# A change to a kernel

A Trainium2 kernel in raw Bass. Each change is traced through the code before it is run; then its result is given, and at the end why.

## The inputs

From the reference program:

~~~python
kernel_name = 'mk_sandwich_d1_jaxref_r8_37dac5'
~~~

The reference program's inputs, by name, type and shape:

~~~text
L0_attn_x: float32 [2, 1024, 128]
L0_attn_gamma_in: float32 [128]
L0_attn_Wq: float32 [128, 1024]
L0_attn_Wk: float32 [128, 1024]
L0_attn_Wv: float32 [128, 1024]
L0_attn_gnn_w: float32 [2, 64, 64]
L0_attn_gnn_b: float32 [2, 64]
L0_attn_lin_w: float32 [64, 64]
L0_attn_lin_b: float32 [64]
L0_attn_Wo: float32 [1024, 128]
L0_attn_gamma_out: float32 [128]
L0_ffn_wqkv: float32 [2, 128, 1536]
L0_ffn_q_scale: float32 [2, 64]
L0_ffn_k_scale: float32 [2, 64]
L0_ffn_wo: float32 [2, 512, 128]
L0_ffn_ln_g: float32 [2, 128]
L0_ffn_ln_b: float32 [2, 128]
L0_ffn_w1: float32 [2, 128, 682]
L0_ffn_b1: float32 [2, 682]
L0_ffn_w2: float32 [2, 341, 128]
L0_ffn_b2: float32 [2, 128]
~~~

## The kernel

This version passes the check below. Parts that the changes do not touch are left out, as marked.

~~~python
from contextlib import ExitStack
import numpy as np
import concourse.bass as bass
from concourse import mybir
F32 = mybir.dt.float32
F32R = mybir.dt.float32r
BF16 = mybir.dt.bfloat16
ACT = mybir.ActivationFunctionType
ALU = mybir.AluOpType
AX = mybir.AxisListType
P = 128
NB, NT, DM = 2, 1024, 128
NBLK = NT // P
HA, DH = 16, 64
HB = 8
INNER = HB * DH
HID = 341
DEPTH = 2
EPS = 1e-5
BIG = float(2.0 ** 100)
class Eng:
    def __init__(self, sem):
        self.sem, self.n, self.ops, self.seen = sem, 0, [], {}
    def need(self, *marks):
        for m in marks:
            if m is not None and self.seen.get(id(m[0]), 0) < m[1]:
                self.seen[id(m[0])] = m[1]
                self.ops.append((m[0], m[1]))
    def do(self, fn, sig=True):
        if sig:
            self.n += 1
        self.ops.append((fn, sig))
        return (self.sem, self.n) if sig else None
    def dma(self, fn, sem, count):
        self.ops.append((fn, sem, count))
    def emit(self, eng):
        for op in self.ops:
            if len(op) == 3:
                op[0](eng).then_inc(op[1], 16)
            elif callable(op[0]):
                ins = op[0](eng)
                if op[1]:
                    ins.then_inc(self.sem, 1)
            else:
                eng.wait_ge(op[0], op[1])
def program(nc, I, OUT):
    with ExitStack() as ctx:
        cnt = [0]
        scope = [ctx]
        def sb(shape, dt=F32):
            cnt[0] += 1
            return scope[0].enter_context(nc.sbuf_tensor(f"t{cnt[0]}", shape, dt))
        def ar(n):
            return sb([P, n])[:, :]
        def sem(name):
            return ctx.enter_context(nc.semaphore(name))
        pe, dve, act, pool, sp = (Eng(sem("s_" + n)) for n in ("pe", "dve", "act", "pool", "sp"))
        PS = ctx.enter_context(nc.psum_tensor("PS", [P, 8 * 512], F32))
        bank_free = [[] for _ in range(8)]
        def bank(k, n=1):
            return PS[:, k * 512:(k + n) * 512]
        def own(k, n=1):
            for b in range(k, k + n):
                pe.need(*bank_free[b])
        def free(k, *marks):
            bank_free[k] = list(marks)
        nload = [0]
        def load(dst, src, after=()):
            s = sem(f"ld{nload[0]}")
            nload[0] += 1
            sp.need(*after)
            sp.dma(lambda e: e.dma_start(dst, src), s, 16)
            return (s, 16)
        x0 = sb([P, 16, DM])
        x_tiles = I["L0_attn_x"].rearrange("b (k p) d -> p (b k) d", p=P)
        m_x = load(x0[:], x_tiles)
        identF = sb([P, P])
# ... lines 78 to 83 left out
        identB = sb([P, P], BF16)
        half = sb([P, 16])
# ... lines 86 to 100 left out
        WO = ar(2048).rearrange("p (h d) -> p h d", h=HA)
        m_wo = load(WO[0:DH, :, :], I["L0_attn_Wo"].rearrange("(h e) n -> e h n", h=HA))
# ... lines 103 to 125 left out
        def layernorm(dst, src, m_src, ks=range(16), gam=None, m_gam=None, bet=None):
            ks = list(ks)
            a, z = ks[0], ks[-1] + 1
            for k in ks:
                dve.need(m_src(k))
                m = dve.do(lambda e, k=k: e.bn_stats(st6[:, k, :], src[:, k, :]))
            dve.need(m)
            for k in ks:
                m = dve.do(lambda e, k=k: e.bn_aggr(mv[:, k, :], st6[:, k, :]))
            dve.need(m)
            m = dve.do(lambda e: e.tensor_scalar(rs[:, a:z], mv[:, a:z, 1], EPS, None, ALU.add))
            pool.need(m, m_half)
            m = pool.do(lambda e: e.tensor_tensor(rs[:, a:z], rs[:, a:z], half[:, a:z], ALU.pow))
            dve.need(m, m_gam)
            out = {}
            for k in ks:
                out[k] = dve.do(lambda e, k=k: e.tensor_scalar(dst[:, k, :], src[:, k, :], mv[:, k, 0:1], rs[:, k:k + 1],
                                                               ALU.subtract, ALU.mult))
            for t, op in ((gam, ALU.mult), (bet, ALU.add)):
                if t is not None:
                    dve.need(out[ks[-1]])
                    m = dve.do(lambda e, t=t, op=op: e.tensor_tensor(dst[:, a:z, :], dst[:, a:z, :],
                                                                    t[:].unsqueeze(1).broadcast_to([P, z - a, DM]), op))
                    out = {k: m for k in ks}
            return out
# ... lines 151 to 231 left out
        t1 = ar(512).rearrange("p (k d) -> p k d", k=8)
# ... lines 233 to 264 left out
        S = [dict() for _ in range(NH)]
# ... lines 266 to 276 left out
        def proj(t):
# ... lines 278 to 281 left out
            for i, (which, T1, b0) in enumerate((("k", K1[r], 6), ("q", Q1[r], 2))):
                sc = 0.125 if which == "q" else 1.0
                for c in range(2):
                    bk = b0 + c
# ... lines 286 to 292 left out
                    mh = act.do(lambda e, T1=T1, sl=sl, bk=bk, sc=sc: e.activation(T1[:, sl], bank(bk), ACT.Copy, scale=sc))
# ... lines 294 to 309 left out
        def projv(t):
# ... lines 311 to 313 left out
            for c in range(2):
                bk = c
# ... lines 316 to 320 left out
                pv = bank(bk).rearrange("p (k d) -> p k d", k=4)
# ... lines 322 to 332 left out
        def smax(t, ib):
            r, s = t % R3, S[t]
            pe.need(s["ql"], s["kl"], m_cmB)
            if True:
                w = (ib + 1) * P
                b0 = 0 if ib >= 4 else ib % 2
                nb = 2 if ib >= 4 else 1
                own(b0, nb)
                for c in range(nb):
                    lo, hi = c * 512, min(w, (c + 1) * 512)
# ... lines 343 to 374 left out
        def av(t, k):
            r, s = t % R3, S[t]
            c, jb, i0, n, o = tiles[k]
            if jb == 0:
                own(4)
            pe.need(s["E"][k], s["vl"], s["va"])
            dst = bank(4)[0:66, i0 - c * 512:512]
            pe.do(lambda e: e.matmul(dst, VH[r][:, jb, :], Eh[:, o:o + n], start=(jb == 0), stop=False), False)
            pe.do(lambda e: e.matmul(dst, VL[r][:, jb, :], Eh[:, o:o + n], start=False, stop=False), False)
            mm = pe.do(lambda e: e.matmul(dst, VH[r][:, jb, :], El[:, o:o + n], start=False, stop=(jb == 4 * c + 3)))
            if jb == 4 * c + 3:
                act.need(mm, old(t - 1, ("g0", c)))
                s["rt", c] = act.do(lambda e: e.copy(RT[:, c * 512:(c + 1) * 512], bank(4)[0:66, :]))
                free(4, s["rt", c])
            s["av"] = mm
        def scores(t, k):
# ... lines 391 to 393 left out
            bk = 2 + k % 2
# ... lines 395 to 406 left out
            mh = act.do(lambda e: e.activation(Eh[:, o:o + n], bank(bk)[:, 0:n], ACT.Exp))
# ... lines 408 to 421 left out
        def graph1(t, c, b0):
# ... lines 423 to 431 left out
            pv = bank(b0, 2).rearrange("p (b x) -> p b x", b=2)[:, :, 0:260].rearrange("p b (k d) -> p b k d", k=2)
# ... lines 433 to 453 left out
            n4 = dve.do(lambda e: e.tensor_tensor(t1[:, ks, :], t1[:, ks, :], g[:, 3, ks].unsqueeze(2).broadcast_to([P, 4, DH]),
# ... lines 455 to 463 left out
        def feats(t, c):
# ... lines 465 to 470 left out
            a = act.do(lambda e: e.copy(F2[:, ks, 0:DH], fF[u][:, ks, :]))
            pool.need(s["ge1", c], old(t - 1, ("gl", c)))
            p = pool.do(lambda e: e.tensor_tensor(gf[:, ks, :], fF[u][:, ks, :], gZ[u][:, 1, ks].unsqueeze(2).broadcast_to([P, 4, DH]),
                                                  ALU.mult))
            dve.need(a, used)
            s["f2", c] = dve.do(lambda e: e.tensor_tensor(F2[:, ks, DH:P], fF[u][:, ks, :], f32(F2[:, ks, 0:DH]), ALU.subtract))
            def rest():
                act.need(p, old(t - 1, ("l2", c)))
                a2 = act.do(lambda e: e.copy(G2[:, ks, 0:DH], gf[:, ks, :]))
# ... lines 480 to 482 left out
        def graph2(t, k):
# ... lines 484 to 486 left out
            if jb == 0:
                own(5)
            dst = bank(5)[:, i0 - c * 512:512]
            pe.do(lambda e: e.matmul(dst, F2[:, jb, :], Eh[:, o:o + n], start=(jb == 0), stop=False), False)
            s.setdefault("l2t", {})[k] = pe.do(lambda e: e.matmul(dst, F2[:, jb, :], El[:, o:o + n], start=False, stop=False))
            if jb == 4 * c + 3:
# ... lines 493 to 497 left out
                s["rt2"] = act.do(lambda e: e.copy(RT2[:, c * 512:(c + 1) * 512], bank(5)))
                free(5, s["rt2"])
                s["l2", c] = mm
        def graph2b(t):
            u, s = t % 2, S[t]
            own(5)
# ... lines 504 to 509 left out
            fb = pool.do(lambda e: e.tensor_tensor(fB, fF[u], gb[:, 1:2, :].broadcast_to([P, 8, DH]), ALU.add))
            s["fuse"] = fb
            dve.need(mm, old(t - 1, "ge2"))
            p1 = dve.do(lambda e: e.tensor_tensor(t3, bank(5).rearrange("p (k d) -> p k d", k=8), bc(gZ[u][:, 3, :]), ALU.mult))
            free(5, p1)
            s["p1"] = p1
            dve.need(p1, fb)
            s["p2"] = dve.do(lambda e: e.tensor_tensor(t3, t3, fB, ALU.add))
        def gelu2(t):
            s = S[t]
            act.need(s["p2"], s["o1"])
            s["ge2"] = act.do(lambda e: e.activation(OF[t % 2][:, :, DH:P], t3, ACT.Gelu))
        def tail(t):
            b, h = divmod(t, HA)
            s = S[t]
            pe.need(s["ge2"], s["o1"])
            for c in range(2):
                own(6 + c)
                for k in range(4):
                    mm = pe.do(lambda e, c=c, k=k: e.transpose(bank(6 + c)[:, k * P:(k + 1) * P], OF[t % 2][:, 4 * c + k, :],
                                                               identF[:]), k == 3)
                act.need(mm, old(t - 1, "y"))
                a = act.do(lambda e, c=c: e.copy(OFT[:, c * 512:(c + 1) * 512], bank(6 + c)))
                free(6 + c, a)
            s["ofT"] = mm
            pe.need(a)
            for c in range(2):
                own(2 + c)
# ... lines 538 to 542 left out
                ks = slice(8 * b + 4 * c, 8 * b + 4 * c + 4)
                d = dve.do(lambda e, c=c, ks=ks: e.tensor_tensor(Y[:, ks, :], Y[:, ks, :],
                                                                 bank(2 + c).rearrange("p (k d) -> p k d", k=4), ALU.add))
                free(2 + c, d)
# ... lines 547 to 550 left out
        proj(0)()
# ... lines 552 to 556 left out
        for t in range(NH + 2):
# ... lines 558 to 562 left out
            if t + 1 < NH:
                lower = proj(t + 1)
# ... lines 565 to 577 left out
            if 0 <= t - 2:
                tail(t - 2)
            for k in range(NTL + LAG):
                if k < NTL:
                    if done:
                        graph2(t - 1, k)
                    if t < NH:
                        scores(t, k)
                if t + 1 < NH and 0 <= k - 2 < 8:
                    smax(t + 1, k - 2)
                if t < NH and k >= LAG:
                    av(t, k - LAG)
                if t < NH and k == 8:
                    graph1(t, 0, 6)
                if t < NH and k == NTL - 1:
                    rest = feats(t, 0)
                    rest()
        m_y = S[NH - 1]["yd"]
        m = layernorm(Y, Y, lambda k: m_y, gam=gam_out, m_gam=m_gout)
        mm_ = m[15]
        m = layernorm(Y, Y, lambda k: mm_)
        dve.need(m[15])
        m_x1 = dve.do(lambda e: e.tensor_tensor(x0[:], x0[:], Y, ALU.add))
        own(7)
        fence = (pe.do(lambda e: e.transpose(bank(7)[:, 0:P], identF[:], identF[:])), m_x1,
                 act.do(lambda e: e.copy(fsc[:, 0:1], identF[:, 0:1])), pool.do(lambda e: e.memset(fsc[:, 1:2], 0.0)))
        free(7, fence[0])
        for q in (pe, dve, act, pool, sp):
            q.need(*fence)
        first.close()
        scope[0] = ctx
        X = ar(2048).rearrange("p (k d) -> p k d", k=16)
        ffn(nc, I, ctx, locals())
        block = ctx.enter_context(nc.Block())
        block.sync(lambda e: sp.emit(e))
        block.tensor(lambda e: pe.emit(e))
        block.vector(lambda e: dve.emit(e))
        block.scalar(lambda e: act.emit(e))
        block.gpsimd(lambda e: pool.emit(e))
def ffn(nc, I, ctx, g):
    pe, dve, act, pool, sp = (g[n] for n in ("pe", "dve", "act", "pool", "sp"))
# ... lines 619 to 992 stand in the diff
    t = np.arange(NT, dtype=f)
    fr = (t[:, None] * inv[None, :]).astype(f)
    fr = np.concatenate([fr, fr], -1).astype(np.float64)
    base = ((hidx + f(0.4 * DH)) / f(1.4 * DH)).astype(f)
    power = ((t - NT // 2) / f(32.0)).astype(f)
    sc = base[None, :].astype(np.float64) ** power[:, None].astype(np.float64)
    sc = np.concatenate([sc, sc], -1)
# ... lines 1000 to 1006 stand in the diff
    nc = bacc.Bacc("TRN2", target_bir_lowering=False, num_devices=1)
    arrays = {k: np.ascontiguousarray(v) for k, v in inputs.items()}
    arrays.update(constants())
    I = {k: nc.dram_tensor("in_" + k, a.shape, mybir.dt.from_np(a.dtype), kind="ExternalInput").ap() for k, a in arrays.items()}
    out = nc.dram_tensor("out_0", (NB, NT, DM), F32, kind="ExternalOutput").ap()
    program(nc, I, out)
    r = run_bass_kernel_spmd(nc, [{"in_" + k: a for k, a in arrays.items()}], core_ids=[0])
    return r.results[0]["out_0"]
~~~

## The check

Each version is built for the chip and then run in the instruction-level simulator with its race detector on. The run must end, and the outputs must be finite and agree with the reference within bounds. A version can fail by a data race, a semaphore race, a deadlock, NaN or inf, wrong values, a read of memory that it has not written, or a refusal by the build. The simulator fills memory that was never written with NaN and refuses most reads of bytes that still belong to an earlier tile.

## Change 1, to the kernel above

~~~diff
--- before.py
+++ after.py
@@ -619,374 +619,401 @@
     X, x0, ar, load, bank, own, free, sb, layernorm = (g[n] for n in (
         "X", "x0", "ar", "load", "bank", "own", "free", "sb", "layernorm"))
     identF, identB, sem, half, fence, OUT = (g[n] for n in ("identF", "identB", "sem", "half", "fence", "OUT"))
-    W3 = 192
-    wqkv = ar(1536)
-    wo = ar(512).rearrange("p (c n) -> p c n", c=4)
-    w1 = ar(2 * HID)
-    w2 = ar(384).rearrange("p (c n) -> p c n", c=3)
+    NA = DEPTH * 16
+    NG = NA // 4
+    QB, KB, VB, OB, SB, TB, FB = 0, 1, 2, 3, 4, 6, 7
+    CH = [(c, min(P, HID - c * P)) for c in range(3)]
+    def of(a):
+        return a // 16, a % 16, a % 16 // 8, a % 8
+    wqkv, wo, w1, w2, b1, lnp, qks, tabl = [], [], [], [], [], [], [], []
     tab = ar(4 * 512).rearrange("p (f k s d) -> p f k s d", f=2, k=8, s=2)
-    tabl = ar(4 * 512).rearrange("p (f k s d) -> p f k s d", f=2, k=8, s=2)
-    qks = ar(4 * DH).rearrange("p (f s d) -> p f s d", f=2, s=2)
-    lnp = ar(2)
-    b2 = ar(DM)
-    b1 = ar(2 * HID)
-    H = ar(2048).rearrange("p (k d) -> p k d", k=16)
-    HT = ar(2048)
+    for l in range(DEPTH):
+        wqkv.append(ar(1536))
+        wo.append(ar(512).rearrange("p (c n) -> p c n", c=4))
+        w1.append(ar(2 * HID))
+        w2.append(ar(384).rearrange("p (c n) -> p c n", c=3))
+        b1.append(ar(6))
+        lnp.append(ar(2))
+        qks.append(ar(4 * DH).rearrange("p (f s d) -> p f s d", f=2, s=2))
+        tabl.append(ar(4 * 512).rearrange("p (f k s d) -> p f k s d", f=2, k=8, s=2))
+    HT = [ar(NT + 2) for _ in range(NB)]
+    KT = [ar(4 * (NT + DH)).rearrange("p (c n) -> p c n", c=4) for _ in range(NB)]
+    QT = [ar(512).rearrange("p (c n) -> p c n", c=4) for _ in range(2)]
+    V = ar(8 * 512).rearrange("p (k n) -> p k n", k=8)
+    VS = ar(8 * 512).rearrange("p (k n) -> p k n", k=8)
     qr = [ar(1024) for _ in range(2)]
     tm = ar(1024)
     sq = ar(1024)
     ss = [ar(16) for _ in range(3)]
-    KT = ar(4 * 1024).rearrange("p (c n) -> p c n", c=4)
-    QT = [ar(512).rearrange("p (c n) -> p c n", c=4) for _ in range(2)]
-    V = ar(8 * 512).rearrange("p (k n) -> p k n", k=8)
-    VP = ar(8 * 512).rearrange("p (k n) -> p k n", k=8)
-    E = ar(8 * W3).rearrange("p (h n) -> p h n", h=8)
-    ET = ar(8 * 256).rearrange("p (h n) -> p h n", h=8)
+    sc8 = [ar(8) for _ in range(3)]
     nmx = [ar(8) for _ in range(2)]
-    sc8 = [ar(8) for _ in range(2)]
     Z = [ar(8) for _ in range(2)]
     rZ = [ar(8) for _ in range(2)]
-    O = ar(512)
+    E = [ar(1024).rearrange("p (h n) -> p h n", h=8) for _ in range(2)]
+    ET = [ar(1024).rearrange("p (h n) -> p h n", h=8) for _ in range(2)]
     OT = ar(512)
-    A = [ar(HID) for _ in range(2)]
-    G = [ar(HID) for _ in range(2)]
-    PT = [ar(384).rearrange("p (c n) -> p c n", c=3) for _ in range(2)]
-    bandF = ar(256)
-    band = sb([P, 256], BF16)
-    m_band = load(bandF, I["c_band"])
+    H = ar(512).rearrange("p (k d) -> p k d", k=4)
+    HF = ar(512)
+    GP = ar(1536).rearrange("p (c n) -> p c n", c=3)
+    PT = ar(1536).rearrange("p (c n) -> p c n", c=3)
+    bandF = ar(256).rearrange("p (s n) -> p s n", s=2)
+    band = sb([P, 2, P], BF16)
+    shm = ar(256).rearrange("p (s n) -> p s n", s=2)
+    m_z = [dve.do(lambda e, t=t: e.memset(t[64:P, 0:1], 0.0)) for t in HT]
+    m_z += [dve.do(lambda e, t=t: e.memset(t[:, :, 0:DH], 0.0)) for t in KT]
+    m_z.append(dve.do(lambda e: e.memset(VS[0:64, 0, :], 0.0)))
+    m_z.append(dve.do(lambda e: e.memset(PT[64:P, 2, :], 1.0)))
+    m_wqkv = [load(wqkv[0], I["L0_ffn_wqkv"][0], after=fence)]
+    m_tab = [load(tab[:, f], I["c_rot"][f].rearrange("(k p) s d -> p k s d", p=P)) for f in range(2)]
+    m_s, m_wo, m_w = [], [], []
+    for l in range(DEPTH):
+        m_s.append([])
+        for s, name in enumerate(("L0_ffn_q_scale", "L0_ffn_k_scale")):
+            src = I[name][l:l + 1, :]
+            m_s[l] += [load(qks[l][:, 0, s, :], src.broadcast_to([P, DH])),
+                       load(qks[l][:, 1, s, 0:32], src[:, 32:64].broadcast_to([P, 32])),
+                       load(qks[l][:, 1, s, 32:64], src[:, 0:32].broadcast_to([P, 32]))]
+        if l == 0:
+            m_band = load(bandF, I["c_band"].rearrange("s p n -> p s n"))
+            m_shm = load(shm, I["c_shift"].rearrange("s p n -> p s n"))
+        else:
+            m_wqkv.append(load(wqkv[l], I["L0_ffn_wqkv"][l]))
+        m_wo.append(load(wo[l], I["L0_ffn_wo"][l].rearrange("(c p) n -> p c n", p=P)))
+        w = [load(w1[l], I["L0_ffn_w1"][l]),
+             load(w2[l][:, 0:2, :], I["L0_ffn_w2"][l][0:256, :].rearrange("(c p) n -> p c n", p=P)),
+             load(w2[l][0:85, 2, :], I["L0_ffn_w2"][l][256:HID, :]),
+             load(w2[l][85:86, 2, :], I["L0_ffn_b2"][l:l + 1, :]),
+             load(lnp[l][:, 0:1], I["L0_ffn_ln_g"][l].rearrange("(d a) -> d a", a=1)),
+             load(lnp[l][:, 1:2], I["L0_ffn_ln_b"][l].rearrange("(d a) -> d a", a=1))]
+        for f in range(2):
+            for c, n in CH:
+                w.append(load(b1[l][0:n, 3 * f + c:3 * f + c + 1],
+                              I["L0_ffn_b1"][l, f * HID + c * P:f * HID + c * P + n].rearrange("(d a) -> d a", a=1)))
+        m_w.append(w)
     dve.need(m_band)
     m_bandB = dve.do(lambda e: e.tensor_copy(band[:], bandF))
-    m_tab = [load(tab[:, f], I["c_rot"][f].rearrange("(k p) s d -> p k s d", p=P)) for f in range(2)]
-    m_h0 = dve.do(lambda e: e.memset(H[:, :, :], 0.0))
+    m_tabl = []
+    for l in range(DEPTH):
+        pool.need(*m_tab, *m_s[l])
+        for f in range(2):
+            for s in range(2):
+                m = pool.do(lambda e, s=s, f=f, l=l: e.tensor_tensor(tabl[l][:, f, :, s, :], tab[:, f, :, s, :],
+                                                                     qks[l][:, f, s:s + 1, :].broadcast_to([P, 8, DH]), ALU.mult))
+        m_tabl.append(m)
     m = layernorm(X, x0, lambda k: None)
     m_X = {k: m[15] for k in range(16)}
-    rel = list(fence)
-    s_shift = [sem("shift0"), sem("shift1")]
-    nsh = [0, 0]
-    def shifted(b, m_src, m_free):
-        sp.need(m_src, *m_free)
-        k0, s_sh = 8 * b, s_shift[b]
-        sp.dma(lambda e: e.dma_start(H[1:P, k0:k0 + 8, 64:128], X[0:P - 1, k0:k0 + 8, 64:128]), s_sh, 16)
-        sp.dma(lambda e: e.dma_start(H[0:1, k0 + 1:k0 + 8, 64:128], X[P - 1:P, k0:k0 + 7, 64:128]), s_sh, 16)
-        nsh[b] += 2
-        pool.need(m_src, *m_free)
-        d = pool.do(lambda e: e.tensor_copy(H[:, k0:k0 + 8, 0:64], X[:, k0:k0 + 8, 0:64]))
-        return [d, (s_sh, 16 * nsh[b])]
-    def transposed(m_src, m_free, affine):
-        out = {}
-        for q in range(4):
-            pe.need(*m_src[q // 2])
-            own(q)
-            for r in range(4):
-                t = pe.do(lambda e, q=q, r=r: e.transpose(bank(q)[:, r * P:(r + 1) * P], H[:, 4 * q + r, :], identF[:]), r == 3)
-            act.need(t, *m_free)
-            if affine:
-                a = act.do(lambda e, q=q: e.activation(HT[:, q * 512:(q + 1) * 512], bank(q), ACT.Identity,
-                                                       bias=lnp[:, 1:2], scale=lnp[:, 0:1]))
-            else:
-                a = act.do(lambda e, q=q: e.copy(HT[:, q * 512:(q + 1) * 512], bank(q)))
-            free(q, a)
-            out.update({4 * q + r: a for r in range(4)})
-        return t, out
-    zero_rows = [m_h0, m_h0]
-    t_h = None
-    htfree = []
-    last = {}
-    for l in range(DEPTH):
-        m_w = [load(wqkv, I["L0_ffn_wqkv"][l], after=rel), load(wo, I["L0_ffn_wo"][l].rearrange("(c p) n -> p c n", p=P)),
-               load(b2, I["L0_ffn_b2"][l:l + 1, :].broadcast_to([P, DM])),
-               load(b1, I["L0_ffn_b1"][l:l + 1, :].broadcast_to([P, 2 * HID]))]
-        m_w2 = [load(w1, I["L0_ffn_w1"][l]),
-                load(w2[:, 0:2, :], I["L0_ffn_w2"][l][0:256, :].rearrange("(c p) n -> p c n", p=P)),
-                load(w2[0:85, 2, :], I["L0_ffn_w2"][l][256:HID, :]),
-                load(lnp[:, 0:1], I["L0_ffn_ln_g"][l].rearrange("(d a) -> d a", a=1)),
-                load(lnp[:, 1:2], I["L0_ffn_ln_b"][l].rearrange("(d a) -> d a", a=1))]
-        m_s = []
-        for s, name in enumerate(("L0_ffn_q_scale", "L0_ffn_k_scale")):
-            src = I[name][l:l + 1, :]
-            m_s += [load(qks[:, 0, s, :], src.broadcast_to([P, DH])),
-                    load(qks[:, 1, s, 0:32], src[:, 32:64].broadcast_to([P, 32])),
-                    load(qks[:, 1, s, 32:64], src[:, 0:32].broadcast_to([P, 32]))]
-        pool.need(*m_tab, *m_s, last.get("rot"))
-        for f in range(2):
-            for s in range(2):
-                m_tl = pool.do(lambda e, s=s, f=f: e.tensor_tensor(tabl[:, f, :, s, :], tab[:, f, :, s, :],
-                                                                   qks[:, f, s:s + 1, :].broadcast_to([P, 8, DH]), ALU.mult))
-        mh = [shifted(b, m_X[8 * b + 7], [zero_rows[b], t_h]) for b in range(NB)]
-        t_h, m_HT = transposed(mh, htfree, False)
-        B = [dict() for _ in range(16)]
-        def at(k, key):
-            return B[k].get(key) if k >= 0 else last.get((key, k))
-        def qkv(k):
-            s, kb, u = B[k], k % 8, k % 2
-            pe.need(m_HT[k], *m_w)
+    B = [dict() for _ in range(NA)]
+    F = [dict() for _ in range(NG)]
+    s_vs = [sem(f"vs{i}") for i in range(4)]
+    n_vs = [0] * 4
+    def at(a, key):
+        return B[a].get(key) if 0 <= a < NA else None
+    def ft(q, key):
+        return F[q].get(key) if 0 <= q < NG else None
+    def xT(q):
+        l, k0, b, kb = of(4 * q)
+        own(FB)
+        pe.need(*(m_X[k0 + r] for r in range(4)))
+        for r in range(4):
+            t = pe.do(lambda e, r=r: e.transpose(bank(FB)[:, r * P:(r + 1) * P], X[:, k0 + r, :], identF[:]), r == 3)
+        act.need(t, *(at(4 * q - 16 + r, "qkv") for r in range(5)), *m_z)
+        act.do(lambda e: e.copy(HT[b][0:64, kb * P:kb * P + 512], bank(FB)[0:64, :]))
+        a = act.do(lambda e: e.copy(HT[b][64:P, kb * P + 1:kb * P + 513], bank(FB)[64:P, :]))
+        free(FB, a)
+        F[q]["xT"] = a
+        F[q]["xr"] = t
+    def qkv(a):
+        s, (l, k, b, kb) = B[a], of(a)
+        pe.need(F[a // 4]["xT"], m_wqkv[l])
+        for c in range(3):
+            own(QB + c)
+            t = pe.do(lambda e, c=c: e.matmul(bank(QB + c), HT[b][:, kb * P:(kb + 1) * P], wqkv[l][:, c * 512:(c + 1) * 512],
+                                              start=True, stop=True), c > 0)
+            if c == 1:
+                t1 = t
+        s["qkv"] = t
+        act.need(t1, at(a - 1, "ss"))
+        m_sq = act.do(lambda e: e.activation(sq, bank(QB, 2), ACT.Square))
+        act.need(t, at(a - 8, "av"))
+        s["v"] = act.do(lambda e: e.copy(V[:, kb, :], bank(VB)))
+        free(VB, s["v"])
+        i = a % 4
+        sp.need(s["v"], at(a - 8, "av"), at(a - 7, "av"), m_z[-2], at(a - 3, "av"))
+        sp.dma(lambda e: e.dma_start(VS[64:P, kb, :], V[0:64, kb, :]), s_vs[i], 16)
+        n_vs[i] += 16
+        if kb < 7:
+            sp.dma(lambda e: e.dma_start(VS[0:64, kb + 1, :], V[64:P, kb, :]), s_vs[i], 16)
+            n_vs[i] += 16
+        s["vs"] = (s_vs[i], n_vs[i])
+        u, w = a % 2, a % 3
+        dve.need(m_sq, at(a - 3, "sc8"))
+        d = dve.do(lambda e: e.tensor_reduce(ss[w], sq.rearrange("p (s d) -> p s d", d=DH), AX.X, ALU.add))
+        s["ss"] = d
+        dve.need(d)
+        d = dve.do(lambda e: e.tensor_scalar(ss[w], ss[w], 1e-24, None, ALU.max))
+        pool.need(d)
+        s["pw"] = pool.do(lambda e: e.tensor_tensor(ss[w], ss[w], half[:], ALU.pow))
+        pv = bank(QB, 2).rearrange("p (s h d) -> p s h d", s=2, d=DH)
+        r4 = qr[u].rearrange("p (s h d) -> p s h d", s=2, d=DH)
+        t4 = tm.rearrange("p (s h d) -> p s h d", s=2, d=DH)
+        dve.need(t1, m_tabl[l], at(a - 2, "tk"), at(a - 1, "rot"))
+        dve.do(lambda e: e.tensor_tensor(r4, pv, tabl[l][:, 0, kb, :, :].unsqueeze(2).broadcast_to([P, 2, 8, DH]), ALU.mult))
+        for hf in range(2):
+            d = dve.do(lambda e, hf=hf: e.tensor_tensor(
+                t4[:, :, :, 32 * hf:32 * hf + 32], pv[:, :, :, 32 - 32 * hf:64 - 32 * hf],
+                tabl[l][:, 1, kb, :, 32 * hf:32 * hf + 32].unsqueeze(2).broadcast_to([P, 2, 8, 32]), ALU.mult))
+        free(QB, d)
+        free(KB, d)
+        dve.need(d)
+        s["rot"] = dve.do(lambda e: e.tensor_tensor(qr[u], qr[u], tm, ALU.add))
+    def norms(a):
+        s, u, w = B[a], a % 2, a % 3
+        kr = qr[u][:, 512:1024].rearrange("p (h d) -> p h d", d=DH)
+        dve.need(s["pw"], s["rot"], at(a - 3, "exp"))
+        s["kn"] = dve.do(lambda e: e.tensor_tensor(kr, kr, ss[w][:, 8:16].unsqueeze(2).broadcast_to([P, 8, DH]), ALU.mult))
+        s["sc8"] = dve.do(lambda e: e.tensor_scalar(sc8[w].rearrange("p (j c) -> p c j", j=2),
+                                                    ss[w][:, 0:8].rearrange("p (c j) -> p c j", j=2), 8.0, None, ALU.mult))
+    def qkT(a, i):
+        s, (l, k, b, kb), u = B[a], of(a), a % 2
+        own(TB)
+        pe.need(s["kn"] if i else s["rot"])
+        for c in range(4):
+            t = pe.do(lambda e, c=c: e.transpose(bank(TB)[:, c * P:(c + 1) * P],
+                                                 qr[u][:, i * 512 + c * P:i * 512 + (c + 1) * P], identF[:]), c == 3)
+        act.need(t, at(a - 15, "sc") if i else at(a - 2, "sc"))
+        dst = KT[b][:, :, DH + kb * P:DH + (kb + 1) * P] if i else QT[u]
+        m = act.do(lambda e: e.copy(dst, bank(TB).rearrange("p (c n) -> p c n", c=4)))
+        free(TB, m)
+        s["tk" if i else "tq"] = t
+        s["kT" if i else "qT"] = m
+    def scores(a):
+        s, (l, k, b, kb), u = B[a], of(a), a % 2
+        pe.need(m_bandB, s["qT"], s["kT"], *m_z)
+        s["sc_"] = []
+        for j in range(2):
+            own(SB + j)
+            rows = slice(64 * j, 64 * j + 64)
+            for c in range(4):
+                for w in range(2):
+                    pe.do(lambda e, j=j, c=c, w=w, rows=rows: e.matmul(
+                        bank(SB + j)[64 * w:64 * w + 64, c * P:(c + 1) * P], QT[u][rows, c, 64 * w:64 * w + 64],
+                        KT[b][rows, c, kb * P + 64 * w:kb * P + 64 * w + P], start=True, stop=False), False)
+                t = pe.do(lambda e, j=j, c=c: e.matmul(bank(SB + j)[:, c * P:(c + 1) * P], identB[:], band[:, 0 if kb else 1, :],
+                                                       start=False, stop=True), c == 3)
+            s["sc_"].append(t)
+        s["sc"] = t
+    def softmax(a):
+        s, u, w = B[a], a % 2, a % 3
+        n4 = [slice(4 * j, 4 * j + 4) for j in range(2)]
+        m_n = []
+        for j in range(2):
+            dve.need(s["sc_"][j], at(a - 2, "exp"))
+            d = dve.do(lambda e, j=j: e.tensor_reduce(nmx[u][:, n4[j]], bank(SB + j).rearrange("p (c n) -> p c n", c=4), AX.X,
+                                                      ALU.max, negate=True))
+            dve.need(d, s["sc8"])
+            m_n.append(dve.do(lambda e, j=j: e.tensor_tensor(nmx[u][:, n4[j]], nmx[u][:, n4[j]], sc8[w][:, n4[j]], ALU.mult)))
+        s["ex"] = []
+        for j in range(2):
+            act.need(m_n[j], at(a - 2, "te"), at(a - 2, "rz"))
+            for c in range(4):
+                n = 4 * j + c
+                m = act.do(lambda e, j=j, c=c, n=n: e.activation(
+                    E[u][:, n, :], bank(SB + j)[:, c * P:(c + 1) * P], ACT.Exp, bias=nmx[u][:, n:n + 1],
+                    scale=sc8[w][:, n:n + 1], accum_out=Z[u][:, n:n + 1]), c == 3)
+            free(SB + j, m)
+            s["ex"].append(m)
+        s["exp"] = m
+    def normalise(a):
+        s, u = B[a], a % 2
+        s["en"] = []
+        for j in range(2):
+            n4 = slice(4 * j, 4 * j + 4)
+            dve.need(s["ex"][j])
+            d = dve.do(lambda e, n4=n4: e.reciprocal(rZ[u][:, n4], Z[u][:, n4]))
+            dve.need(d)
+            s["en"].append(dve.do(lambda e, n4=n4: e.tensor_tensor(
+                E[u][:, n4, :], E[u][:, n4, :], rZ[u][:, n4].unsqueeze(2).broadcast_to([P, 4, P]), ALU.mult)))
+        s["rz"] = s["en"][1]
+    def eT(a):
+        s, u = B[a], a % 2
+        s["eT"] = []
+        for j in range(2):
+            own(SB + j)
+            pe.need(s["en"][j])
+            for c in range(4):
+                t = pe.do(lambda e, j=j, c=c: e.transpose(bank(SB + j)[:, c * P:(c + 1) * P], E[u][:, 4 * j + c, :], identF[:]),
+                          c == 3)
+            q = act if j else dve
+            q.need(t, at(a - 2, "av"))
+            dst, src = ET[u][:, 4 * j:4 * j + 4, :], bank(SB + j).rearrange("p (c n) -> p c n", c=4)
+            m = q.do((lambda e, dst=dst, src=src: e.copy(dst, src)) if j else
+                     (lambda e, dst=dst, src=src: e.tensor_copy(dst, src)))
+            free(SB + j, m)
+            s["eT"].append(m)
+        s["te"] = t
+    def av(a):
+        s, (l, k, b, kb), u = B[a], of(a), a % 2
+        own(OB)
+        pe.need(s["vs"], at(a - 1, "vs") if kb else m_z[-2], s["v"], *s["eT"])
+        for j in range(2):
+            for c in range(4):
+                h = 2 * c + j
+                for w, v in enumerate((VS, V)):
+                    t = pe.do(lambda e, j=j, c=c, h=h, w=w, v=v: e.matmul(
+                        bank(OB)[64 * j:64 * j + 64, c * P + 64 * w:c * P + 64 * w + 64], v[:, kb, h * DH:(h + 1) * DH],
+                        ET[u][:, 4 * j + c, 64 * w:64 * w + 64], start=True, stop=True), h == 7 and w == 1)
+        s["av"] = t
+        act.need(t, at(a - 1, "wo"))
+        s["oT"] = act.do(lambda e: e.copy(OT, bank(OB)))
+        free(OB, s["oT"])
+    def proj(a):
+        s, (l, k, b, kb) = B[a], of(a)
+        own(VB)
+        pe.need(s["oT"], m_wo[l])
+        for c in range(4):
+            t = pe.do(lambda e, c=c: e.matmul(bank(VB)[:, 0:P], OT[:, c * P:(c + 1) * P], wo[l][:, c, :],
+                                              start=(c == 0), stop=(c == 3)), c == 3)
+        s["wo"] = t
+        dve.need(t, m_X[k], F[a // 4]["xr"])
+        m_X[k] = dve.do(lambda e: e.tensor_tensor(X[:, k, :], X[:, k, :], bank(VB)[:, 0:P], ALU.add))
+        free(VB, m_X[k])
+    def shift(q):
+        s, (l, k0, b, kb) = F[q], of(4 * q)
+        own(FB)
+        pe.need(m_shm, *(m_X[k0 + r] for r in range(4)), m_X[k0 - 1] if kb else None)
+        r0 = 0 if kb else 1
+        pv = bank(FB)[:, 0:256].rearrange("p (r d) -> p r d", r=4)
+        pe.do(lambda e: e.matmul(pv, shm[:, 0, :], X[:, k0:k0 + 4, 64:P], start=True, stop=False), False)
+        t = pe.do(lambda e: e.matmul(pv[:, r0:4, :], shm[:, 1, :], X[:, k0 + r0 - 1:k0 + 3, 64:P], start=False, stop=True))
+        s["sh"] = t
+        act.need(t, ft(q - 1, "hT"))
+        a = act.do(lambda e: e.copy(H[:, :, 64:P], pv))
+        free(FB, a)
+        pool.need(*(m_X[k0 + r] for r in range(4)), ft(q - 1, "hT"))
+        p = pool.do(lambda e: e.tensor_copy(H[:, :, 0:64], X[:, k0:k0 + 4, 0:64]))
+        dve.need(a, p)
+        s["nrm"] = lambda: layernorm(H, H, lambda k: None, ks=range(4))[3]
+    def hT(q):
+        s, l = F[q], q // 4
+        m = s["nrm"]()
+        own(FB)
+        pe.need(m)
+        for r in range(4):
+            t = pe.do(lambda e, r=r: e.transpose(bank(FB)[:, r * P:(r + 1) * P], H[:, r, :], identF[:]), r == 3)
+        s["hT"] = t
+        act.need(t, ft(q - 1, "up"), *m_w[l])
+        s["hf"] = act.do(lambda e: e.activation(HF, bank(FB), ACT.Identity, bias=lnp[l][:, 1:2], scale=lnp[l][:, 0:1]))
+        free(FB, s["hf"])
+    def gate(q, c):
+        s, l, n = F[q], q // 4, CH[c][1]
+        own(FB)
+        pe.need(s["hf"], *m_w[l])
+        t = pe.do(lambda e: e.matmul(bank(FB)[0:n, :], w1[l][:, HID + c * P:HID + c * P + n], HF, start=True, stop=True))
+        act.need(t, ft(q - 1, "pt"))
+        m = act.do(lambda e: e.activation(GP[0:n, c, :], bank(FB)[0:n, :], ACT.Identity, bias=b1[l][0:n, 3 + c:4 + c]))
+        free(FB, m)
+        if c == 2:
+            act.need(m)
+            act.do(lambda e: e.activation(GP[:, 0:2, :], GP[:, 0:2, :], ACT.Gelu))
+            s["ge"] = act.do(lambda e: e.activation(GP[0:n, 2, :], GP[0:n, 2, :], ACT.Gelu))
+    def up(q, c):
+        s, l, n = F[q], q // 4, CH[c][1]
+        own(FB)
+        s["up"] = pe.do(lambda e: e.matmul(bank(FB)[0:n, :], w1[l][:, c * P:c * P + n], HF, start=True, stop=True))
+        dve.need(s["up"], s["ge"], ft(q - 1, "dn"), *m_z, *m_w[l])
+        s["pt"] = dve.do(lambda e: e.scalar_tensor_tensor(PT[0:n, c, :], bank(FB)[0:n, :], b1[l][0:n, c:c + 1], GP[0:n, c, :],
+                                                          ALU.add, ALU.mult))
+        free(FB, s["pt"])
+    def down(q):
+        s, (l, k0, b, kb) = F[q], of(4 * q)
+        own(FB)
+        pe.need(s["pt"], *m_w[l])
+        for r in range(4):
             for c in range(3):
-                own(c)
-                s["qkv%d" % c] = pe.do(lambda e, c=c: e.matmul(bank(c), HT[:, k * P:(k + 1) * P], wqkv[:, c * 512:(c + 1) * 512],
-                                                               start=True, stop=True))
-            s["HT"] = s["qkv2"]
-            act.need(s["qkv2"], at(k - 1, "ss"), at(k - 7, "av"))
-            m_sq = [act.do(lambda e, c=c: e.activation(sq[:, c * 512:(c + 1) * 512], bank(c), ACT.Square)) for c in range(2)]
-            a_s = m_sq[1]
-            act.do(lambda e: e.copy(V[:, kb, :], bank(2)), False)
-            s["v"] = act.do(lambda e: e.copy(VP[0:64, kb, :], bank(2)[64:P, :]))
-            free(2, s["v"])
-            pv = bank(0, 2).rearrange("p (s h d) -> p s h d", s=2, d=DH)
-            r4 = qr[u].rearrange("p (s h d) -> p s h d", s=2, d=DH)
-            t4 = tm.rearrange("p (s h d) -> p s h d", s=2, d=DH)
-            dve.need(s["qkv1"], m_tl, at(k - 2, "tqk"), at(k - 1, "rot"))
-            for i in range(2):
-                dve.need(m_sq[i])
-                d = dve.do(lambda e, i=i: e.tensor_tensor(r4[:, i], pv[:, i], tabl[:, 0, kb, i:i + 1, :].broadcast_to([P, 8, DH]),
-                                                          ALU.mult))
-                for hf in range(2):
-                    d = dve.do(lambda e, i=i, hf=hf: e.tensor_tensor(
-                        t4[:, i, :, 32 * hf:32 * hf + 32], pv[:, i, :, 32 - 32 * hf:64 - 32 * hf],
-                        tabl[:, 1, kb, i:i + 1, 32 * hf:32 * hf + 32].broadcast_to([P, 8, 32]), ALU.mult))
-                free(i, d)
-            w = k % 3
-            dve.need(a_s, at(k - 3, "sc8"), at(k - 3, "kn"))
-            d2 = dve.do(lambda e: e.tensor_reduce(ss[w], sq.rearrange("p (s d) -> p s d", d=DH), AX.X, ALU.add))
-            s["ss"] = d2
-            dve.need(d2, d)
-            s["rot"] = dve.do(lambda e: e.tensor_tensor(qr[u], qr[u], tm, ALU.add))
-            d2 = dve.do(lambda e: e.tensor_scalar(ss[w], ss[w], 1e-24, None, ALU.max))
-            pool.need(d2)
-            p = pool.do(lambda e: e.tensor_tensor(ss[w], ss[w], half[:], ALU.pow))
-            dve.need(p, s["rot"], at(k - 2, "exp"))
-            s["kn"] = dve.do(lambda e: e.tensor_tensor(r4[:, 1], r4[:, 1], ss[w][:, 8:16].unsqueeze(2).broadcast_to([P, 8, DH]),
-                                                       ALU.mult))
-            s["sc8"] = dve.do(lambda e: e.tensor_scalar(sc8[u].rearrange("p (j c) -> p c j", j=2),
-                                                        ss[w][:, 0:8].rearrange("p (c j) -> p c j", j=2), 8.0, None, ALU.mult))
-        def qkT(k):
-            s, kb, u = B[k], k % 8, k % 2
-            for i in range(2):
-                own(2 + i)
-                pe.need(s["kn"] if i else s["rot"])
-                for c in range(4):
-                    t = pe.do(lambda e, i=i, c=c: e.transpose(bank(2 + i)[:, c * P:(c + 1) * P],
-                                                              qr[u][:, i * 512 + c * P:i * 512 + (c + 1) * P], identF[:]), c == 3)
-                act.need(t, at(k - 2, "sc"))
-                dst = KT[:, :, kb * P:(kb + 1) * P] if i else QT[u]
-                a = act.do(lambda e, i=i, dst=dst: e.copy(dst, bank(2 + i).rearrange("p (c n) -> p c n", c=4)))
-                free(2 + i, a)
-            s["tqk"], s["qkT"] = t, a
-        sv = bank(4, 4).rearrange("p (b q) -> p b q", b=4)
-        def scores(k):
-            s, kb, u = B[k], k % 8, k % 2
-            lo = 0 if kb else DH
-            s["lo"] = lo
-            pe.need(s["qkT"], m_bandB)
-            for b in range(4):
-                own(4 + b)
-                j = b // 2
-                rows = slice(64 * j, 64 * j + 64)
-                for q in range(2):
-                    hp = 2 * (b % 2) + q
-                    o = W3 * q
-                    pe.do(lambda e, b=b, o=o, rows=rows, hp=hp: e.matmul(
-                        bank(4 + b)[:, o + lo:o + W3], QT[u][rows, hp, :], KT[rows, hp, kb * P - DH + lo:kb * P + P],
-                        start=True, stop=False), False)
-                    t = pe.do(lambda e, b=b, o=o: e.matmul(bank(4 + b)[:, o + lo:o + W3], identB[:], band[:, DH + lo:256],
-                                                           start=False, stop=True), q == 1)
-                dve.need(t, at(k - 2, "exp"))
-                pb = bank(4 + b)[:, 0:2 * W3].rearrange("p (q n) -> p q n", q=2)
-                d = dve.do(lambda e, b=b, pb=pb: e.tensor_reduce(nmx[u][:, 2 * b:2 * b + 2], pb[:, :, lo:W3], AX.X, ALU.max,
-                                                                 negate=True))
-                dve.need(d)
-                d = dve.do(lambda e, b=b: e.tensor_tensor(nmx[u][:, 2 * b:2 * b + 2], nmx[u][:, 2 * b:2 * b + 2],
-                                                          sc8[u][:, 2 * b:2 * b + 2], ALU.mult))
-                act.need(d, at(k - 1, "te"), at(k - 2, "rz"))
-                for q in range(2):
-                    a = act.do(lambda e, b=b, q=q, pb=pb: e.activation(
-                        E[:, 2 * b + q, lo:W3], pb[:, q, lo:W3], ACT.Exp, bias=nmx[u][:, 2 * b + q:2 * b + q + 1],
-                        scale=sc8[u][:, 2 * b + q:2 * b + q + 1], accum_out=Z[u][:, 2 * b + q:2 * b + q + 1]))
-                free(4 + b, a)
-                s["exp%d" % b] = a
-            s["sc"], s["exp"] = t, a
-            dve.need(a, at(k - 2, "o"))
-            s["rz"] = dve.do(lambda e: e.reciprocal(rZ[u], Z[u]))
-        def eT(k):
-            s = B[k]
-            lo = s["lo"]
-            for b in range(4):
-                own(4 + b)
-                pe.need(s["exp%d" % b])
-                for q in range(2):
-                    t = pe.do(lambda e, b=b, q=q: e.transpose(bank(4 + b)[:, 256 * q + P:256 * q + 256], E[:, 2 * b + q, DH:W3],
-                                                              identF[:]), q == 1)
-                if lo == 0:
-                    for q in range(2):
-                        t = pe.do(lambda e, b=b, q=q: e.transpose(bank(4 + b)[0:DH, 256 * q:256 * q + P], E[:, 2 * b + q, 0:DH],
-                                                                  identF[:]), q == 1)
-                pb = bank(4 + b).rearrange("p (q n) -> p q n", q=2)
-                q, cp = (act, "copy") if b % 2 else (dve, "tensor_copy")
-                q.need(t, at(k - 1, "av"))
-                fn = (lambda e, o, i: e.copy(o, i)) if b % 2 else (lambda e, o, i: e.tensor_copy(o, i))
-                a = q.do(lambda e, b=b, pb=pb, fn=fn: fn(e, ET[:, 2 * b:2 * b + 2, P:256], pb[:, :, P:256]))
-                if lo == 0:
-                    a = q.do(lambda e, b=b, pb=pb, fn=fn: fn(e, ET[0:DH, 2 * b:2 * b + 2, 0:P], pb[0:DH, :, 0:P]))
-                free(4 + b, a)
-                s["eT%d" % b] = a
-            s["te"] = t
-        def av(k):
-            s, kb, u = B[k], k % 8, k % 2
-            own(3)
-            pe.need(s["v"], *(s["eT%d" % b] for b in range(4)))
-            for n in range(8):
-                h = 2 * (n % 4) + n // 4
-                dst = bank(3)[:, n * DH:(n + 1) * DH]
-                t = pe.do(lambda e, n=n, h=h, dst=dst: e.matmul(dst, ET[:, n, P:256], V[:, kb, h * DH:(h + 1) * DH],
-                                                                start=True, stop=(s["lo"] > 0)), n == 7)
-                if s["lo"] == 0:
-                    t = pe.do(lambda e, n=n, h=h, dst=dst: e.matmul(dst, ET[0:DH, n, 0:P], VP[0:DH, kb - 1, h * DH:(h + 1) * DH],
-                                                                    start=False, stop=True), n == 7)
-            s["av"] = t
-            dve.need(t, s["rz"], at(k - 1, "to"))
-            s["o"] = dve.do(lambda e: e.tensor_tensor(O.rearrange("p (c j d) -> p j c d", c=4, j=2),
-                                                      bank(3).rearrange("p (j c d) -> p j c d", j=2, c=4),
-                                                      rZ[u].rearrange("p (j c) -> p j c", j=2).unsqueeze(3).broadcast_to([P, 2, 4, DH]),
-                                                      ALU.mult))
-            free(3, s["o"])
-        def out(k):
-            s = B[k]
-            pe.need(s["o"])
-            own(3)
-            for c in range(4):
-                t = pe.do(lambda e, c=c: e.transpose(bank(3)[:, c * P:(c + 1) * P], O[:, c * P:(c + 1) * P], identF[:]), c == 3)
-            s["to"] = t
-            act.need(t, at(k - 1, "wo"))
-            a = act.do(lambda e: e.copy(OT, bank(3)))
-            free(3, a)
-            return a
-        def out2(k, a):
-            s = B[k]
-            pe.need(a)
-            own(3)
-            for c in range(4):
-                t = pe.do(lambda e, c=c: e.matmul(bank(3)[:, 0:P], OT[:, c * P:(c + 1) * P], wo[:, c, :],
-                                                  start=(c == 0), stop=(c == 3)), c == 3)
-            s["wo"] = t
-            dve.need(t, *mh[k // 8])
-            d = dve.do(lambda e: e.tensor_tensor(X[:, k, :], X[:, k, :], bank(3)[:, 0:P], ALU.add))
-            free(3, d)
-            m_X[k] = d
-        qkv(0)
-        qkT(0)
-        for k in range(17):
-            if k < 16:
-                scores(k)
-            if k > 0:
-                av(k - 1)
-            if k + 1 < 16:
-                qkv(k + 1)
-            if k > 0:
-                a = out(k - 1)
-            if k < 16:
-                eT(k)
-            if k > 0:
-                out2(k - 1, a)
-            if k + 1 < 16:
-                qkT(k + 1)
-        last = {"rot": B[15]["rot"]}
-        for k in range(16):
-            for key, m in B[k].items():
-                last[(key, k - 16)] = m
-        dve.need(*m_w)
-        mhs = [shifted(b, m_X[8 * b + 7], [t_h]) for b in range(NB)]
-        mn = []
-        for b in range(NB):
-            dve.need(mhs[b][1])
-            m = layernorm(H, H, lambda k, b=b: mhs[b][0], ks=range(8 * b, 8 * b + 8))
-            mn.append([m[8 * b + 7]])
-        act.need(*m_w2)
-        t_h, m_HT = transposed(mn, [B[15]["HT"]], True)
-        dve.need(t_h)
-        zero_rows = [dve.do(lambda e, b=b: e.memset(H[0:1, 8 * b, 64:128], 0.0)) for b in range(NB)]
-        for b in range(NB):
-            ks = slice(8 * b, 8 * b + 8)
-            dve.need(*mhs[0], *mhs[1])
-            d = dve.do(lambda e, ks=ks: e.tensor_tensor(X[:, ks, :], X[:, ks, :], b2.unsqueeze(1).broadcast_to([P, 8, DM]), ALU.add))
-        dve.need(d)
-        C = [dict() for _ in range(16)]
-        def atc(k, key):
-            return C[k].get(key) if k >= 0 else last.get((key, k))
-        def up(k):
-            s, u = C[k], k % 2
-            pe.need(m_HT[k], *m_w2)
-            b0 = 2 * u
-            for c in (1, 0):
-                own(b0 + c)
-                s["w1%d" % c] = pe.do(lambda e, c=c: e.matmul(bank(b0 + c)[:, 0:HID], HT[:, k * P:(k + 1) * P],
-                                                              w1[:, c * HID:(c + 1) * HID], start=True, stop=True))
-            dve.need(s["w11"], atc(k - 2, "tp"))
-            d1 = dve.do(lambda e: e.tensor_tensor(G[u], bank(b0 + 1)[:, 0:HID], b1[:, HID:2 * HID], ALU.add))
-            free(b0 + 1, d1)
-            dve.need(s["w10"])
-            d2 = dve.do(lambda e: e.tensor_tensor(A[u], bank(b0)[:, 0:HID], b1[:, 0:HID], ALU.add))
-            free(b0, d2)
-            act.need(d1)
-            a = act.do(lambda e: e.activation(G[u], G[u], ACT.Gelu))
-            s["ge"] = (a, d2)
-        def mid(k):
-            s, u = C[k], k % 2
-            dve.need(*s["ge"])
-            d = dve.do(lambda e: e.tensor_tensor(G[u], G[u], A[u], ALU.mult))
-            pe.need(d)
-            bk = 4 + u
-            own(bk)
-            for c in range(3):
-                n = min(P, HID - c * P)
-                t = pe.do(lambda e, c=c, n=n: e.transpose(bank(bk)[0:n, c * P:(c + 1) * P], G[u][:, c * P:c * P + n], identF[:]),
-                          c == 2)
-            s["tp"] = t
-            act.need(t, atc(k - 2, "w2"))
-            act.do(lambda e: e.copy(PT[u][:, 0:2, :], bank(bk)[:, 0:256].rearrange("p (c n) -> p c n", c=2)), False)
-            a = act.do(lambda e: e.copy(PT[u][0:85, 2, :], bank(bk)[0:85, 256:384]))
-            free(bk, a)
-            s["pt"] = a
-        def down(k):
-            s, u = C[k], k % 2
-            bk = 6 + u
-            pe.need(s["pt"])
-            own(bk)
-            for c in range(3):
-                n = min(P, HID - c * P)
-                t = pe.do(lambda e, c=c, n=n: e.matmul(bank(bk)[:, 0:P], PT[u][0:n, c, :], w2[0:n, c, :],
-                                                       start=(c == 0), stop=(c == 2)), c == 2)
-            s["w2"] = t
-            dve.need(t)
-            m_X[k] = dve.do(lambda e: e.tensor_tensor(X[:, k, :], X[:, k, :], bank(bk)[:, 0:P], ALU.add))
-            free(bk, m_X[k])
-        for k in range(18):
-            if k < 16:
-                up(k)
-            if 0 <= k - 1 < 16:
-                mid(k - 1)
-            if 0 <= k - 2 < 16:
-                down(k - 2)
-        for k in range(16):
-            for key, m in C[k].items():
-                last[(key, k - 16)] = m
-        htfree = [C[15]["w10"]]
-        rel = [m_X[15], C[15]["w2"]]
-    m = layernorm(X, X, lambda k: m_X[k])
-    dve.need(m[15])
+                n = (P, P, 86)[c]
+                t = pe.do(lambda e, r=r, c=c, n=n: e.matmul(bank(FB)[:, r * P:(r + 1) * P], PT[0:n, c, r * P:(r + 1) * P],
+                                                            w2[l][0:n, c, :], start=(c == 0), stop=(c == 2)), r == 3 and c == 2)
+        s["dn"] = t
+        dve.need(t, s["sh"], ft(q + 1, "sh"))
+        m = dve.do(lambda e: e.tensor_tensor(X[:, k0:k0 + 4, :], X[:, k0:k0 + 4, :],
+                                             bank(FB).rearrange("p (r d) -> p r d", r=4), ALU.add))
+        free(FB, m)
+        for r in range(4):
+            m_X[k0 + r] = m
     s_out = sem("s_out")
-    for b in range(NB):
-        ks = slice(8 * b, 8 * b + 8)
-        d = dve.do(lambda e, ks=ks: e.tensor_tensor(x0[:, ks, :], x0[:, ks, :], X[:, ks, :], ALU.add))
+    def finish(q):
+        l, k0, b, kb = of(4 * q)
+        ks = slice(k0, k0 + 4)
+        m = layernorm(X, X, lambda k: m_X[k], ks=range(k0, k0 + 4))
+        dve.need(m[k0 + 3])
+        d = dve.do(lambda e: e.tensor_tensor(x0[:, ks, :], x0[:, ks, :], X[:, ks, :], ALU.add))
         sp.need(d)
-        sp.dma(lambda e, b=b, ks=ks: e.dma_start(OUT[b].rearrange("(k p) d -> p k d", p=P), x0[:, ks, :]), s_out, 16)
-    sp.ops.append((s_out, 32))
+        sp.dma(lambda e: e.dma_start(OUT[b].rearrange("(k p) d -> p k d", p=P)[:, kb:kb + 4, :], x0[:, ks, :]), s_out, 16)
+    def ff(k, slot):
+        q, o = divmod(k - 6, 4)
+        if 0 <= q < NG:
+            if o == 0 and slot == 0:
+                shift(q)
+            elif o == 1 and slot == 0:
+                hT(q)
+            elif o == 1 and slot > 0:
+                gate(q, slot - 1)
+            elif o == 2 and slot == 0:
+                gate(q, 2)
+            elif o == 2 and slot == 2:
+                up(q, 0)
+            elif o == 3 and slot < 2:
+                up(q, 1 + slot)
+        if o == 0 and 0 <= q - 1 < NG:
+            if slot == 1:
+                down(q - 1)
+            elif slot == 2:
+                xT(q + 3) if q + 3 < NG else finish(q - 1)
+    for q in range(4):
+        xT(q)
+    qkv(0)
+    norms(0)
+    qkT(0, 0)
+    qkT(0, 1)
+    qkv(1)
+    for k in range(6 + 4 * NG + 1):
+        now, nxt, was = k < NA, k + 1 < NA, 0 <= k - 1 < NA
+        if now:
+            scores(k)
+            softmax(k)
+        if nxt:
+            norms(k + 1)
+        ff(k, 0)
+        if now:
+            normalise(k)
+        if k + 2 < NA:
+            qkv(k + 2)
+        if nxt:
+            qkT(k + 1, 0)
+        if was:
+            av(k - 1)
+        if nxt:
+            qkT(k + 1, 1)
+        ff(k, 1)
+        if now:
+            eT(k)
+        if was:
+            proj(k - 1)
+        ff(k, 2)
+    sp.ops.append((s_out, 16 * 4))
 def constants():
     i = np.arange(P)
     causal = np.zeros((2, P, P), np.float32)
     causal[0] = np.where(i[None, :] <= i[:, None], 0.0, -BIG)
     causal[1] = causal[0].T
-    j = np.arange(2 * P) - P
-    diff = i[:, None] - j[None, :]
-    band = np.where((diff >= 0) & (diff <= 64), 0.0, -BIG).astype(np.float32)
+    c = np.arange(P)[None, :]
+    w = i[:, None] % DH
+    ok = (c - DH <= w) & (w <= c)
+    band = np.stack([ok, ok & ((i[:, None] >= DH) | (c >= DH))])
+    band = np.where(band, 0.0, -BIG).astype(np.float32)
+    shift = np.zeros((2, P, P), np.float32)
+    shift[0, i[:-1], i[1:]] = 1.0
+    shift[1, P - 1, 0] = 1.0
     f = np.float32
     hidx = np.arange(0, DH, 2, dtype=f)
     inv = (f(1.0) / np.power(f(10000.0), hidx / f(DH))).astype(f)
@@ -1000,7 +1027,7 @@
     sign = np.concatenate([-np.ones(DH // 2), np.ones(DH // 2)])
     cos, sin = np.cos(fr), np.sin(fr) * sign
     rot = np.stack([np.stack([cos * sc, cos / sc], 1), np.stack([sin * sc, sin / sc], 1)]).astype(f)
-    return {"c_ident": np.eye(P, dtype=f), "c_causal": causal, "c_band": band, "c_rot": rot}
+    return {"c_ident": np.eye(P, dtype=f), "c_causal": causal, "c_band": band, "c_shift": shift, "c_rot": rot}
 def kernel(**inputs):
     import concourse.bacc as bacc
     from concourse.bass_utils import run_bass_kernel_spmd
~~~

### Trace

**Step 1. Inventory.**
- Buffers: weights and `tabl` become one copy per layer. `HT` becomes two [128, 1026] tiles, and `KT` two tiles with 64 extra columns. `VS` replaces `VP`; `E` and `ET` become pairs; `H` shrinks to 4 blocks; `HF`, `GP`, `PT`, `shm` are new or reshaped.
- PSUM: QB, KB, VB, OB = 0, 1, 2, 3; SB = 4, 5; TB = 6; FB = 7.
- Semaphores: `s_vs[0..3]` are new, `shift0/1` go, and each `load` has its own.
- Schedule: 32 attention steps (`NA`) are interleaved with 8 FFN groups (`NG`), in a loop of 39 trips.
- Constants: new `c_band` [2,128,128] and `c_shift`. The output leaves in four DMAs.

**Step 2. Deadlock.** Every `need` takes a mark from an operation already recorded, or `None`. Recording order therefore satisfies every wait. The final wait is `(s_out, 16 * 4)`. `finish(q-1)` runs at o==0, slot 2 when q+3 ≥ 8, so q = 5..8 and four DMAs give 64. The last, q=8, needs k=38, and `range(39)` reaches it. No cycle exists.

**Step 3. Marks still missing when used.** In trip k, `qkv(k+2)` precedes `av(k-1)`, so `at(a-3,"av")` in its `sp.need` is `None`. Does `s_vs[a%4]` then race? Its former user is a-4 = k-2. `av(k-2)` was recorded in trip k-1 and waits on that semaphore on PE. The matmul of `qkv(k+2)` comes later on PE, ACT's copy waits for it, and SP waits on `s["v"]`. The new increments follow the old wait. The repeated wait in `av(k-1)` is dropped by `seen`. The two DMAs of one block share a semaphore, but only their total is waited for (32 when kb<7, 16 when kb=7). The null wait is redundant.

**Step 4. VS and V contents.** Block a writes `VS[64:P,kb]`, last read by `av(a-8)`, and `VS[0:64,kb+1]`, last read by `av(a-7)`; both marks exist at that time (k-6 and k-5). V's overwrite waits on `av(a-8)`, which itself waited for both DMAs reading the old V. `VS[0:64,0]` holds zeros from `m_z[-2]`, the fifth of six marks, and no DMA targets it because of `if kb < 7`. Reads in `av` wait on this block's and the preceding block's DMAs. All bytes are written before use.

**Step 5. Window arithmetic.** For half w, keys begin at kb·128−64+64w because KT is offset by 64. Query-key difference is ii−c+64, so 0..64 means c−64 ≤ ii ≤ c, exactly `ok`. At kb=0, band 1 masks c<64 for the half w=0, where KT holds zeros. Values for w=0 come from VS (preceding 64 rows, then first 64), for w=1 from V. Output partition 64j+d of chunk c is head 2c+j, matching `wo`'s `(c p)`.

**Step 6. Scores in PSUM.** For each c, two start=True matmuls write partitions 0-63 and 64-127, then the band matmul adds over all 128. The Trainium skill's PSUM page says a first matmul clears bits over the bank for the quadrants it writes. The w=1 start touches quadrants 2-3 only, so w=0's bits survive until the band add. Clearing bits of finished columns is harmless. Row tile 64j stays in bank 4+j.

**Step 7. HT and token shift.** `xT` writes rows 64-127 one column to the right; column 0 is memset. In layer 1, xT(4) at k=10 writes columns 1..512, and column 512 is read by layer 0's `qkv(4)`; the wait covers r = 0..4. xT(5) writes up to column 1024, inside 1026. xT(4) follows down(0) in slot 1 of the same trip, and qkv(16) is recorded at k=14.

**Step 8. Rotation buffers.** DVE waits `m_sq` before reading banks 0-1, so ACT and DVE do not collide and `d` frees both. `qr[u]` waits on `tk(a-2)`, recorded in trip k-1. `ss[a%3]` waits on `sc8(a-3)`; `sc8` waits on `exp(a-3)`; `sq` on `ss(a-1)`. Operands keep one PSUM input and three free dimensions.

**Step 9. Softmax buffers.** E waits for `te(a-2)` and `rz(a-2)`, Z likewise, ET for `av(a-2)`, OT for `wo(a-1)`, KT for `sc(a-15)`, which also follows `sc(a-16)`, and QT for `sc(a-2)`. Unsignalled Exps precede a signalled one on ACT, a strict FIFO by the Trainium skill's TensorE page. `normalise` waits on that mark.

**Step 10. FFN group.** Could shift(q) see X[k0-1] already changed by down(q-1)? Shift is slot 0, down slot 1, and down waits `ft(q+1,"sh")`. The shift matrix gives out[i]=X[i-1], and matrix 1 brings row 127 of the earlier block; for kb=0, r0=1 leaves row 0 zero. H's overwrite by ACT and Pool waits for the earlier `hT`. DVE waits both before `layernorm(H, H, ...)` runs. HF waits `up(q-1)`, GP waits `pt(q-1)`, PT waits `dn(q-1)`, recorded two trips before up(q,0).

**Step 11. Bias rows.** PT row 85 is 1.0 from the memset; `up` writes only rows 0..84 for c=2, and `down` contracts 86 rows with b2 in `w2[85]`. `b1` column 3+c is the gate half, matching the `HID + c*P` weights. Unwritten rows of GP, w2 and b1 are not read. `scalar_tensor_tensor` has one PSUM tensor and starts at partition 0.

**Step 12. Bank 7.** It serves shift, down, xT, hT, gate and up in turn; each ends with `free(FB, ...)` before the next `own(FB)`. Bank 2 alternates between V and proj in the same way.

**Step 13. Space and semaphores.** The new FFN tiles come to 46432 words, 185728 bytes per partition. X and x0 add 16384, giving 202112, against about 212992 usable. Visible small tiles take a few hundred bytes; the other survivors of `first.close()` are in left-out lines. FFN loads rise from 33 to 44 semaphores, below the 256 on the core, of which some are reserved, unless the unseen part is very large. No overflow is shown.

**Step 14. Forecast.** No ordering, value or initialisation fault was found. The riskiest new access is the VS DMA over a shared semaphore, closed by the path through `sp.need(s["v"], ...)` and PE order. What remains is the space held by unseen tiles and an unseen builder limit. A pass is the likelier result.

Verdict before the run: it passes the check (chance of passing: 82 in 100).

### Result

The version passed the check.

## Why change 1 passed

A near version failed with a data race:

~~~text
RaceCondition: Serialization hazard (Pool instruction with Q7 core 0 writing SBUF partitions 64-79 then Pool instruction with Q7 core 4 writing SBUF partitions 64-79): the earlier instruction is Pool instruction #301 and engine Pool is only synchronized with Pool instructions through #299 when the current instruction issues; two Q7 cores both reading, or both writing, the same 16 SBUF partitions at the same time can corrupt data and hang the Pool engine (seen on trn2 hardware). Make the Pool engine wait for the earlier instruction's completion before it issues the current one.
Earlier instruction:
[cut]
~~~

From that version to this one (the hunks that bear on the fault; one other is left out):

~~~diff
--- before.py
+++ after.py
@@ -660,8 +660,8 @@
     band = sb([P, 2, P], BF16)
     shm = ar(256).rearrange("p (s n) -> p s n", s=2)
-    m_z = [pool.do(lambda e, t=t: e.memset(t[64:P, 0:1], 0.0)) for t in HT]
-    m_z += [pool.do(lambda e, t=t: e.memset(t[:, :, 0:DH], 0.0)) for t in KT]
-    m_z.append(pool.do(lambda e: e.memset(VS[0:64, 0, :], 0.0)))
-    m_z.append(pool.do(lambda e: e.memset(PT[64:P, 2, :], 1.0)))
+    m_z = [dve.do(lambda e, t=t: e.memset(t[64:P, 0:1], 0.0)) for t in HT]
+    m_z += [dve.do(lambda e, t=t: e.memset(t[:, :, 0:DH], 0.0)) for t in KT]
+    m_z.append(dve.do(lambda e: e.memset(VS[0:64, 0, :], 0.0)))
+    m_z.append(dve.do(lambda e: e.memset(PT[64:P, 2, :], 1.0)))
     m_wqkv = [load(wqkv[0], I["L0_ffn_wqkv"][0], after=fence)]
     m_tab = [load(tab[:, f], I["c_rot"][f].rearrange("(k p) s d -> p k s d", p=P)) for f in range(2)]
~~~

The easiest place to break was the initialisation of partial tiles. `t[64:P, 0:1]` in `HT` and `PT[64:P, 2, :]` start at partition 64, while `t[:, :, 0:DH]` in `KT` starts at 0. This version issues all six on `dve.do`, which has no Q7 cores.

The near version issued them on `pool.do` with no wait between them. The message gives the rule: two Q7 cores may not both write the same 16 partitions unless Pool waits for the earlier instruction. Cores are counted from the operand's start partition, so in an `HT` memset core 0 writes 64-79. In the full-height `KT` memset core 4 writes them. Different tiles do not help. The printed part of the message does not show the operands. The pair is likely the second `HT` memset, as #301, followed by the first `KT` memset; Pool was synchronized only through #299.

The Pool work left in the printed new FFN code (`tabl`, the `pow` operations, the copy into `H`) covers all partitions from 0, so each core keeps its own 16. The one hunk left out of the diff is not shown; the diff is headed as holding the hunks that bear on the fault.

On a chip. No chip run of this version is shown, and a pass in the simulator leaves that open.

The trace in hindsight. The forecast was right. Steps 2 to 12, on waits, contents and reuse, carried it. The recounts agree: 39 trips, four output DMAs giving 64, six `m_z` marks, 46432 words or 185728 bytes, 202112 with `X` and `x0`, and loads rising from 33 to 44.

The gap is an omission. No step asked which engine runs the memsets that start at partition 64, or whether Pool instructions keep one core per 16 partitions. Steps 4 and 7 used the memsets only for their contents.

Step 13 rested on left-out lines for the surviving tiles and the other semaphores; the result settles both for this build. It settles the shared `s_vs` doubt of step 3 for the simulator only.

To carry over. When initialisations of partial-height tiles are placed on or moved off Pool, count the Q7 cores from each operand's start partition and look for a completion wait between neighbouring Pool instructions whose starts differ, even when they write different tiles.
